# A change to a kernel

A Trainium2 kernel in raw Bass. Each change is traced through the code before it is run; then its result is given, and at the end why.

## The inputs

From the reference program:

~~~python
kernel_name = 'mk_xattn_ffn_d2_seqx_r4_8facd6'
~~~

The reference program's inputs, by name, type and shape:

~~~text
x: float32 [2, 1024, 256]
ctx_1024: float32 [2, 64, 256]
mask_BxSxS2_bk0: bool [2, 1024, 64]
L0_xattn_Wq: float32 [256, 1024]
L0_xattn_Wkv: float32 [256, 2048]
L0_xattn_Wo: float32 [1024, 256]
L0_xattn_ln1_w: float32 [256]
L0_xattn_ln1_b: float32 [256]
L0_xattn_ln2_w: float32 [256]
L0_xattn_ln2_b: float32 [256]
L0_ffn_gate_w: float32 [256, 8]
L0_ffn_w1: float32 [8, 256, 1024]
L0_ffn_b1: float32 [8, 1024]
L0_ffn_w2: float32 [8, 1024, 256]
L0_ffn_b2: float32 [8, 256]
L0_ffn_gamma: float32 [256]
L0_ffn_beta: float32 [256]
L1_xattn_Wq: float32 [256, 256]
L1_xattn_Wkv: float32 [256, 512]
L1_xattn_Wproj: float32 [256, 256]
L1_xattn_bproj: float32 [256]
L1_ffn_W1: float32 [256, 1024]
L1_ffn_b1: float32 [1024]
L1_ffn_quantum_phases: float32 [1024]
L1_ffn_quantum_weights_real: float32 [1024]
L1_ffn_quantum_weights_imag: float32 [1024]
L1_ffn_W2: float32 [1024, 256]
L1_ffn_b2: float32 [256]
~~~

## The kernel

This version passes the check below. Parts that the changes do not touch are left out, as marked.

~~~python
from contextlib import ExitStack
import numpy as np
import concourse.bass as bass
from concourse import mybir
P = 128
BATCH, TOK, D = 2, 1024, 256
CTX = 64
TILES = BATCH * TOK // P
TPB = TOK // P
DC = D // P
EPS = 1e-5
HEADS0, DH0 = 16, 64
INNER = HEADS0 * DH0
PAIRS = HEADS0 // 2
KEYS = TOK + CTX
KCH = TPB + 1
FF = 1024
E = 8
SLOT_TILES = 2 * (TILES + E // 2)
ROUND = 12582912.0
LEAD = 8
ALU = mybir.AluOpType
ACT = mybir.ActivationFunctionType
AX = mybir.AxisListType
# ... lines 25 to 30 left out
def layer_norm_transposed(nc, tag, x, h, ps, ident, affine, out_t, nested, add_residual, keep_rows=False):
    with ExitStack() as ctx:
        sb = lambda n, s, dt=F32: ctx.enter_context(nc.sbuf_tensor(f"{tag}_{n}", s, dt))
        sem = lambda n: ctx.enter_context(nc.semaphore(f"{tag}_{n}"))
# ... lines 35 to 40 left out
        stats_done, agg, rstd_ready = sem("stats_done"), sem("agg"), sem("rstd_ready")
        const_ready, staged, transposed, evacuated = sem("const_ready"), sem("staged"), sem("transposed"), sem("evacuated")
        resid = sem("resid")
# ... lines 44 to 46 left out
        def _(dve):
            def statistics(src, r):
# ... lines 49 to 52 left out
                nc.vector.tensor_tensor(mean[:], mean_e, mean_o, ALU.add).then_inc(agg, 1)
                nc.vector.tensor_tensor(diff[:], mean_e, mean_o, ALU.subtract).then_inc(agg, 1)
                nc.vector.tensor_tensor(ve[:], m2_e, m2_o, ALU.add).then_inc(agg, 1)
# ... lines 56 to 58 left out
                nc.vector.tensor_scalar(ve[:], ve[:], 1.0 / D, EPS, ALU.mult, ALU.add).then_inc(agg, 1)
                dve.wait_ge(agg, 7 * r + 6)
                nc.vector.tensor_tensor(ve[:], ve[:], diff[:], ALU.add).then_inc(agg, 1)
# ... lines 62 to 64 left out
            if nested:
# ... lines 66 to 69 left out
                if add_residual:
                    nc.vector.tensor_tensor(x[:, :, :], x[:, :, :], h[:, :, :], ALU.add).then_inc(resid, 1)
# ... lines 72 to 105 left out
        def _(act):
            act.sem_inc(evacuated, LEAD)
            with act.Fori(0, TILES // 4) as g:
                for c in range(DC):
                    act.wait_ge(transposed, g * DC + c + 1 + LEAD)
                    dst = out_t[:, c, ds(g * 4 * P, 4 * P)]
                    if affine is None:
                        nc.scalar.activation(dst, ps[:, c, :], ACT.Copy).then_inc(evacuated, 1)
                    else:
                        w, b = affine
                        nc.scalar.activation(dst, ps[:, c, :], ACT.Identity, bias=b[:, c:c + 1],
# ... lines 117 to 122 left out
def vector_columns():
    at, out = 0, {}
    for name, n in VECTORS:
        out[name] = (at, at + n // P)
        at += n // P
    return out
def load_and_prepare(nc, a, x_sb, ctx_sb, ctx_t, ctx_ln_t, ident, ps, vecs):
    with ExitStack() as ctx:
        sb = lambda n, s, dt=F32: ctx.enter_context(nc.sbuf_tensor(f"prep_{n}", s, dt))
        sem = lambda n: ctx.enter_context(nc.semaphore(f"prep_{n}"))
# ... lines 133 to 135 left out
        x_loaded, ctx_loaded, vec_loaded = sem("x_loaded"), sem("ctx_loaded"), sem("vec_loaded")
        id_zero, id_ready, step, pool_step = sem("id_zero"), sem("id_ready"), sem("step"), sem("pool_step")
        turned, evac = sem("turned"), sem("evac")
# ... lines 139 to 156 left out
        def _(dve):
# ... lines 158 to 162 left out
            nc.vector.tensor_scalar(ve[:], mv[:, 1:2], EPS, None, ALU.add).then_inc(step, 1)
# ... lines 164 to 177 left out
        def _(act):
            act.wait_ge(turned, DC)
            for c in range(DC):
                nc.scalar.activation(ctx_t[:, c, :], ps[:, 0, c * P:(c + 1) * P], ACT.Copy).then_inc(evac, 1)
            act.wait_ge(turned, DC + 1)
            nc.scalar.activation(vecs[:, :], ps[:, 2, 0:VROWS], ACT.Copy).then_inc(evac, 1)
            act.wait_ge(evac, DC + 1)
            act.wait_ge(turned, 2 * DC + 1)
            w, b = (vecs[:, slice(*vector_columns()[n])] for n in ("L0_xattn_ln1_w", "L0_xattn_ln1_b"))
            for c in range(DC):
                nc.scalar.activation(ctx_ln_t[:, c, :], ps[:, 1, c * P:(c + 1) * P], ACT.Identity,
                                     bias=b[:, c:c + 1], scale=w[:, c:c + 1]).then_inc(evac, 1)
# ... lines 190 to 201 stand in the diff
        sem = lambda n: ctx.enter_context(nc.semaphore(f"at_{n}"))
        w_pair = sb("w_pair", [P, 3, DC, P])
        wo = sb("wo", [P, PAIRS, D])
        lnb = sb("lnb", [P, DC, KPAD])
        q_split = sb("q_split", [P, 2, TOK], F32R)
        k_split = sb("k_split", [P, 2, KEYS], F32R)
        v_split = sb("v_split", [P, 2, KCH, 2, DH0], F32R)
        q_st = sb("q_st", [P, 2, TOK], F32R)
        k_st = sb("k_st", [P, 2, 2, KEYS], F32R)
# ... lines 211 to 217 stand in the diff
        qk_proj, v_proj, qk_high, qk_low, v_high, v_low = (
            sem(n) for n in ("qk_proj", "v_proj", "qk_high", "qk_low", "v_high", "v_low"))
        a_stacked, b_stacked, va_stacked, vb_stacked = (sem(n) for n in ("a_stacked", "b_stacked", "va_stacked", "vb_stacked"))
        s_done, max_done, exp_done, rden_done, normed = (sem(n) for n in ("s_done", "max_done", "exp_done", "rden_done", "normed"))
# ... lines 222 to 239 stand in the diff
                return pt[:, part, buf, 4 * g:4 * g + 4, cols], ps[:, bank, :].rearrange("p (c q) -> p c q", c=4)
            return pt[:, part, buf, KCH - 1, :], ps[:, bank, 0:2 * P]
        @block.sync
        def _(sp):
            for s in (a_stacked, b_stacked, va_stacked, vb_stacked):
                sp.sem_inc(s, LEAD)
            def load_weights(p):
                for i, (name, at) in enumerate((("L0_xattn_Wq", 0), ("L0_xattn_Wkv", 0), ("L0_xattn_Wkv", INNER))):
                    sp.dma_start(w_pair[:, i], a[name].rearrange("(c p) n -> p c n", p=P)[:, :, ds(p * P + at, P)]
                                 ).then_inc(w_loaded, 16)
            def stack(h, done):
                rows = slice(DH0 * h, DH0 * h + DH0)
                for half in range(2):
                    to = slice(DH0 * half, DH0 * half + DH0)
                    sp.dma_start(q_st[to, h, :].bitcast(F32), q_split[rows, half, :].bitcast(F32)).then_inc(done, 16)
                    sp.dma_start(k_st[to, h, :, :].bitcast(F32), k_split[rows, :, :].bitcast(F32)).then_inc(done, 16)
            with sp.Fori(0, BATCH) as b:
                sp.wait_ge(v_proj, b * (PAIRS * 3) + LEAD)
                sp.dma_start(lnb[:, :, 0:TOK], ln_t[:, :, ds(b * TOK, TOK)]).then_inc(lnb_loaded, 16)
                for i in range(2):
                    at = TOK + i * CTX
                    sp.dma_start(lnb[:, :, at:at + CTX], ctx_ln_t[:, :, ds(b * CTX, CTX)]).then_inc(lnb_loaded, 16)
                with sp.Fori(0, PAIRS) as p:
                    k = b * PAIRS + p
                    sp.wait_ge(v_proj, k * 3 + LEAD)
                    load_weights(p)
                    sp.wait_ge(qk_low, (k + 1) * SPLITS + LEAD)
                    stack(0, a_stacked)
                    sp.wait_ge(v_low, (k + 1) * 3 + LEAD)
                    sp.wait_ge(pv_done, k * 8 - 4 + LEAD)
                    sp.dma_start(v_st[:, 0].bitcast(F32), v_split[:, 0].bitcast(F32)).then_inc(va_stacked, 16)
                    sp.wait_ge(s_done, k * 16 + LEAD)
                    stack(1, b_stacked)
                    sp.wait_ge(pv_done, k * 8 + LEAD)
                    sp.dma_start(v_st[:, 1].bitcast(F32), v_split[:, 1].bitcast(F32)).then_inc(vb_stacked, 16)
            sp.wait_ge(v_proj, BATCH * PAIRS * 3 + LEAD)
# ... lines 276 to 319 stand in the diff
                if c0 == 0:
                    pe.wait_ge(pt_low, u * (5 * NQ // 2) + j * 5 + 5 + LEAD)
                    pe.wait_ge(o_done, u * (NQ // 2) + j + LEAD)
                for c in range(c0, c1):
                    for part in range(2):
                        mm = nc.tensor.matmul(ps[:, OB, 0:2 * P], v_st[:, h, c].rearrange("p l d -> p (l d)"),
                                              pt[:, part, j % 2, c, :], start=(c == 0 and part == 0),
                                              stop=(c == KCH - 1 and part == 1))
                if c1 == KCH:
                    mm.then_inc(pv_done, 1)
            def project_qk(which, pieces):
                for bank, at, w in pieces:
                    for c in range(DC):
                        mm = nc.tensor.matmul(ps[:, bank, 0:w], w_pair[:, which, c, :], lnb[:, c, at:at + w],
                                              start=(c == 0), stop=(c == DC - 1))
                    mm.then_inc(qk_proj, 1)
            def project_v():
                for bank, c0, n in V_PIECES:
                    for c in range(n):
                        for f in range(DC):
                            mm = nc.tensor.matmul(ps[:, bank, c * P:(c + 1) * P], lnb[:, f, (c0 + c) * P:(c0 + c + 1) * P],
                                                  w_pair[:, 2, f, :], start=(f == 0), stop=(f == DC - 1))
                    mm.then_inc(v_proj, 1)
# ... lines 343 to 358 stand in the diff
                        j, cuts = (m - 2) // 2, ([0, 2, 5], [5, 7, 9])[m % 2]
                        h, dk = heads[j // (NQ // 2)]
                        if m % 2 == 0 and j % (NQ // 2) == 0:
                            pe.wait_ge(vb_stacked if h else va_stacked, (k + dk + 1) * 16 + LEAD)
# ... lines 363 to 385 stand in the diff
            project_qk(1, K_PIECES)
            with pe.Fori(0, BATCH) as b:
                pe.wait_ge(x_added, b * TPB + LEAD)
                phase(b * HEADS0, b * PAIRS, [(0, 0)], True, True)
                with pe.Fori(1, PAIRS) as p:
                    k = b * PAIRS + p
                    pe.wait_ge(lnb_loaded, b * 48 + 48)
                    phase(k * 2 - 1, k, [(1, -1), (0, 0)], True, True)
                phase(b * HEADS0 + (HEADS0 - 1), b * PAIRS + PAIRS, [(1, -1)], False, False)
                pe.wait_ge(wo_loaded, 16)
                pe.wait_ge(o_done, (b + 1) * (HEADS0 * NQ // 2) + LEAD)
                for i in range(TPB):
                    if i >= 4:
                        pe.wait_ge(x_added, b * TPB + i - 3 + LEAD)
                    for pr in range(PAIRS):
                        mm = nc.tensor.matmul(ps[:, i % 4, 0:D], ot[:, pr, i * P:(i + 1) * P], wo[:, pr, :],
                                              start=(pr == 0), stop=(pr == PAIRS - 1))
# ... lines 403 to 409 stand in the diff
                for i, (bank, at, w) in enumerate(pieces):
                    act.wait_ge(qk_proj, k * SPLITS + i0 + i + 1 + LEAD)
                    if i0 + i == 0:
                        act.wait_ge(a_stacked, k * 64 + LEAD)
                        act.wait_ge(b_stacked, k * 64 + LEAD)
                    nc.scalar.activation(dst[:, 0, at:at + w], ps[:, bank, 0:w], ACT.Copy, scale=scale).then_inc(qk_high, 1)
            def high_v(k):
                for i, (bank, c0, n) in enumerate(V_PIECES):
                    act.wait_ge(v_proj, k * 3 + i + 1 + LEAD)
                    if i == 0:
                        act.wait_ge(va_stacked, k * 16 + LEAD)
                        act.wait_ge(vb_stacked, k * 16 + LEAD)
# ... lines 422 to 433 stand in the diff
                if g == 0:
                    act.wait_ge(pv_done, u * (NQ // 2) + n // 2 - 1 + LEAD)
                dst, src = pt_group(0, n, g)
                nc.scalar.activation(dst, src, ACT.Copy).then_inc(pt_high, 1)
            def low_rows(u, j):
                act.wait_ge(pv_done, u * (NQ // 2) + j + 1 + LEAD)
# ... lines 440 to 464 stand in the diff
                phase(b * HEADS0, b * PAIRS, [(0, 0)], True, True)
                with act.Fori(1, PAIRS) as p:
                    k = b * PAIRS + p
                    phase(k * 2 - 1, k, [(1, -1), (0, 0)], True, True)
# ... lines 469 to 475 stand in the diff
                for i, (bank, at, w) in enumerate(pieces):
                    dve.wait_ge(qk_high, k * SPLITS + i0 + i + 1 + LEAD)
                    nc.vector.scalar_tensor_tensor(dst[:, 1, at:at + w], ps[:, bank, 0:w], scale, dst[:, 0, at:at + w],
                                                   ALU.mult, ALU.subtract).then_inc(qk_low, 1)
            def low_v(k):
                for i, (bank, c0, n) in enumerate(V_PIECES):
                    dve.wait_ge(v_high, k * 3 + i + 1 + LEAD)
# ... lines 483 to 495 stand in the diff
                nc.vector.tensor_tensor(dst, src, pt_group(0, n, g)[0], ALU.subtract).then_inc(pt_low, 1)
            def join(u, j, h, pair):
                dve.wait_ge(o_low_done, u * (NQ // 2) + j + 1 + LEAD)
                cols = slice((j % (NQ // 2)) * 2 * P, (j % (NQ // 2)) * 2 * P + 2 * P)
                nc.vector.tensor_tensor(ot[DH0 * h:DH0 * h + DH0, pair, cols], ps[0:DH0, OB, 0:2 * P], o_low[:, :],
# ... lines 501 to 516 stand in the diff
                        low_pt(u, m, 1)
                        if m % 2 == 1:
                            low_pt(u, m, 2)
                    if n == nt and project:
                        low_qk(k + 1, 0, Q_PIECES, 0)
                    if n == nt + 1 and project:
                        low_qk(k + 1, 1, K_PIECES, len(Q_PIECES))
            low_qk(0, 0, Q_PIECES, 0)
            low_qk(0, 1, K_PIECES, len(Q_PIECES))
            with dve.Fori(0, BATCH) as b:
                phase(b * HEADS0, b * PAIRS, [(0, 0)], [0], True, True)
                with dve.Fori(1, PAIRS) as p:
                    k = b * PAIRS + p
                    phase(k * 2 - 1, k, [(1, -1), (0, 0)], [p - 1, p], True, True)
                phase(b * HEADS0 + (HEADS0 - 1), b * PAIRS + PAIRS, [(1, -1)], [PAIRS - 1], False, False)
                for i in range(TPB):
                    dve.wait_ge(wo_done, b * TPB + i + 1 + LEAD)
                    nc.vector.tensor_tensor(x_sb[:, b * TPB + i, :], ps[:, i % 4, 0:D], x_sb[:, b * TPB + i, :],
                                            ALU.add).then_inc(x_added, 1)
            dve.wait_ge(x_added, BATCH * TPB + LEAD)
def route(nc, a, outer, xn_t, h, ps):
    slots = nc.dram_tensor("slot_rows", [SLOT_TILES * P, D], F32, kind="Internal").ap()
    results = nc.dram_tensor("slot_results", [SLOT_TILES * P, D], F32, kind="Internal").ap()
    keep = lambda n, s, dt=F32: outer.enter_context(nc.sbuf_tensor(f"moe_{n}", s, dt, side="right"))
    slot = [keep(f"slot{k}", [P, TILES], U32) for k in range(2)]
    share = [keep(f"share{k}", [P, TILES]) for k in range(2)]
    tile_expert = keep("tile_expert", [P, SLOT_TILES], I32)
    gather_route(nc, a, xn_t, ps, slot, share, tile_expert)
    with ExitStack() as c1:
# ... lines 546 to 557 left out
        def _(pool):
            pool.wait_ge(zeroed, 16)
            for k in range(2):
                for t in range(TILES):
                    pool.indirect_dma_start(slots[:, :], bass.IndirectOffsetOnAxis(ap=slot[k][:, t:t + 1], axis=0),
                                            h[:, t, :], None).then_inc(scattered, 16)
            pool.wait_ge(scattered, 16 * 2 * TILES)
    return slots, results, slot, share, tile_expert
def run_experts(nc, a, x_sb, ident, ps, gamma, beta, tables):
    slots, results, slot, share, tile_expert = tables
    expert_tiles(nc, a, ident, ps, gamma, beta, slots, results, tile_expert)
    combine(nc, x_sb, slot, share, results)
def gather_route(nc, a, xn_t, ps, slot, share, tile_expert):
    with ExitStack() as ctx:
        sb = lambda n, s, dt=F32: ctx.enter_context(nc.sbuf_tensor(f"rt_{n}", s, dt))
        sem = lambda n: ctx.enter_context(nc.semaphore(f"rt_{n}"))
# ... lines 574 to 585 left out
        gw_loaded, const, logits_done, v, exped, counted = (sem(n) for n in ("gw", "const", "logits", "v", "exped", "counted"))
# ... lines 587 to 615 left out
        def _(act):
            act.wait_ge(v, 2)
            nc.scalar.activation(prob[:, :, :], work[:, :, :], ACT.Exp).then_inc(exped, 1)
        @block.vector
        def _(dve):
# ... lines 621 to 633 left out
            step(V.tensor_reduce(red[:], logits, AX.X, ALU.max))
            step(V.tensor_tensor(work[:], logits, bcast(red), ALU.subtract))
            dve.wait_ge(exped, 1)
            step(V.tensor_reduce(red[:], prob[:], AX.X, ALU.add))
            step(V.reciprocal(red[:], red[:]))
            step(V.tensor_tensor(prob[:], prob[:], bcast(red), ALU.mult))
            dve.wait_ge(const, 5)
            def pick(one, top):
                step(V.tensor_reduce(top[:], prob[:], AX.X, ALU.max))
                step(V.tensor_tensor(work[:], prob[:], bcast(top), ALU.is_equal))
                step(V.tensor_tensor(work[:], work[:], rank, ALU.mult))
                step(V.tensor_reduce(red[:], work[:], AX.X, ALU.max))
                step(V.tensor_tensor(one[:], bcast(red), rank, ALU.is_equal))
            pick(one1, top1)
            step(V.scalar_tensor_tensor(prob[:], one1[:], -4.0, prob[:], ALU.mult, ALU.add))
            pick(one2, top2)
            step(V.tensor_tensor(red[:], top1[:], top2[:], ALU.add))
            step(V.reciprocal(red[:], red[:]))
            step(V.tensor_tensor(share[0][:], top1[:], red[:], ALU.mult))
            step(V.tensor_tensor(share[1][:], top2[:], red[:], ALU.mult))
            V.tensor_tensor(ohs[:], one1[:], one2[:], ALU.add).then_inc(counted, 1)
# ... lines 655 to 657 left out
            while s < TILES:
                step(V.tensor_copy(scan[1 - src][:, 0:s, :], scan[src][:, 0:s, :]))
                step(V.tensor_tensor(scan[1 - src][:, s:, :], scan[src][:, s:, :], scan[src][:, :TILES - s, :], ALU.add))
                src, s = 1 - src, 2 * s
            inclusive = scan[src]
            step(V.tensor_scalar(padded[:], inclusive[:, TILES - 1, :], 1.0 / P, 127.0 / P - 0.5 + 0.5 / P, ALU.mult, ALU.add))
            step(V.tensor_scalar(padded[:], padded[:], ROUND, None, ALU.add))
# ... lines 665 to 667 left out
            while s < E:
                step(V.tensor_copy(escan[1 - es][:, 0:s], escan[es][:, 0:s]))
                step(V.tensor_tensor(escan[1 - es][:, s:], escan[es][:, s:], escan[es][:, :E - s], ALU.add))
# ... lines 671 to 674 left out
            step(V.tensor_tensor(base[:], base[:], prefix, ALU.add))
            step(V.tensor_tensor(base[:], base[:], start[:, :].unsqueeze(1).to_broadcast(TE), ALU.add))
            for k, one in enumerate((one1, one2)):
                step(V.tensor_tensor(work[:], one[:], base[:], ALU.mult))
                step(V.tensor_reduce(red[:], work[:], AX.X, ALU.add))
                step(V.tensor_copy(slot[k][:], red[:]))
# ... lines 681 to 683 left out
            step(V.tensor_reduce(tsum[:], cmp[:], AX.X, ALU.add))
            step(V.tensor_scalar(tile_expert[:], tsum[:], float(E - 1), None, ALU.min))
def expert_tiles(nc, a, ident, ps, gamma, beta, slots, results, tile_expert):
    with ExitStack() as ctx:
        sb = lambda n, s, dt=F32: ctx.enter_context(nc.sbuf_tensor(f"ex_{n}", s, dt))
        sem = lambda n: ctx.enter_context(nc.semaphore(f"ex_{n}"))
        FC = FF // P
# ... lines 691 to 699 left out
        w_loaded = sem("w_loaded")
        rows_loaded, b1_loaded, b2_loaded, stored = ([sem(f"{n}{j}") for j in range(2)]
                                                     for n in ("rows_loaded", "b1_loaded", "b2_loaded", "stored"))
        x_turned, x_evac, h_done, h_biased, h_act = (sem(n) for n in ("x_turned", "x_evac", "h_done", "h_biased", "h_act"))
        g_turned, g_evac_act, g_evac_dve, y_done, y_biased = (sem(n) for n in ("g_turned", "g_evac_act", "g_evac_dve", "y_done", "y_biased"))
        XB, HB, TB, YB = 0, 1, 5, 7
# ... lines 706 to 739 left out
        def _(pe):
# ... lines 741 to 758 left out
            def turn_hidden(s, j):
# ... lines 760 to 762 left out
                for f in range(FC):
                    mm = nc.tensor.transpose(ps[:, TB + f // 4, (f % 4) * P:(f % 4) * P + P],
# ... lines 765 to 792 left out
        def _(act):
            for s in (x_evac, h_act, g_evac_act):
                act.sem_inc(s, LEAD)
            def rows_out(s, j):
                act.wait_ge(x_turned, s + 1 + LEAD)
                act.wait_ge(h_done, s - 1 + LEAD)
                for c in range(DC):
                    nc.scalar.activation(xt[:, j, c, :], ps[:, XB, c * P:(c + 1) * P], ACT.Identity,
                                         bias=beta[:, c:c + 1], scale=gamma[:, c:c + 1]).then_inc(x_evac, 1)
# ... lines 802 to 804 left out
            def hidden_out(s, j):
                act.wait_ge(g_turned, s * 2 + 1 + LEAD)
                act.wait_ge(y_done, s - 1 + LEAD)
                nc.scalar.activation(hid_t[:, j, 0:4, :], ps[:, TB, :].rearrange("p (f q) -> p f q", f=4),
                                     ACT.Copy).then_inc(g_evac_act, 1)
# ... lines 810 to 823 left out
        def _(dve):
            for s in (h_biased, g_evac_dve, y_biased):
                dve.sem_inc(s, LEAD)
            def add_b1(s, u, j):
# ... lines 828 to 830 left out
                nc.vector.tensor_tensor(hid[:, j, :].rearrange("p (b n) -> p b n", b=2), ps[:, HB + 2 * j:HB + 2 * j + 2, :],
                                        b1r[:, j, :].rearrange("p (b n) -> p b n", b=2), ALU.add).then_inc(h_biased, 1)
            def hidden_out(s, j):
                dve.wait_ge(g_turned, s * 2 + 2 + LEAD)
                dve.wait_ge(y_done, s - 1 + LEAD)
                nc.vector.tensor_copy(hid_t[:, j, 4:8, :], ps[:, TB + 1, :].rearrange("p (f q) -> p f q", f=4)
                                      ).then_inc(g_evac_dve, 1)
            def add_b2(s, u, j):
# ... lines 839 to 841 left out
                nc.vector.tensor_tensor(y[:, j, :], ps[:, YB, 0:D], b2r[:, j, :], ALU.add).then_inc(y_biased, 1)
# ... lines 843 to 853 left out
def combine(nc, x_sb, slot, share, results):
    with ExitStack() as ctx:
# ... lines 856 to 861 left out
        def _(pool):
            for n in range(2 * TILES):
                if n >= NBUF:
                    pool.wait_ge(added, n - NBUF + 1)
                pool.indirect_dma_start(got[:, n % NBUF, :], None, results[:, :],
                                        bass.IndirectOffsetOnAxis(ap=slot[n % 2][:, n // 2:n // 2 + 1], axis=0)
                                        ).then_inc(gathered[n % NBUF], 16)
        @block.vector
        def _(dve):
            for n in range(2 * TILES):
# ... lines 872 to 875 left out
                nc.vector.scalar_tensor_tensor(x_sb[:, t, :], got[:, n % NBUF, :], share[n % 2][:, t:t + 1],
                                               x_sb[:, t, :], ALU.mult, ALU.add).then_inc(added, 1)
            dve.wait_ge(added, 2 * TILES)
def masked_attention(nc, a, x_sb, h_t, ctx_t, ident, ps):
    HEADS, DH, HALF = 16, 16, 8
    with ExitStack() as ctx:
        sb = lambda n, s, dt=F32: ctx.enter_context(nc.sbuf_tensor(f"ma_{n}", s, dt))
        sem = lambda n: ctx.enter_context(nc.semaphore(f"ma_{n}"))
# ... lines 884 to 895 left out
        top, negtop, den = sb("top", [P, 2, HEADS]), sb("negtop", [P, 2, HEADS]), sb("den", [P, 2, HEADS])
# ... lines 897 to 899 left out
        w_loaded, m_loaded, const, dupd, kv_done, k_out, v_out, prep = (sem(n) for n in (
            "w_loaded", "m_loaded", "const", "dupd", "kv_done", "k_out", "v_out", "prep"))
        vb_ready, q_done, q_evac, s_done, capped, shifted, exped, rec, summed, normed, t_done = (sem(n) for n in (
            "vb_ready", "q_done", "q_evac", "s_done", "capped", "shifted", "exped", "rec", "summed", "normed", "t_done"))
        t_act, t_dve, o_done, o_evac, p_done, x_added, etop_done = (sem(n) for n in (
# ... lines 905 to 915 left out
        def _(pool):
# ... lines 917 to 927 left out
            with pool.Fori(0, BATCH) as b:
                pool.wait_ge(o_done, b * 2 + LEAD)
# ... lines 930 to 938 left out
        def _(pe):
# ... lines 940 to 955 left out
            with pe.Fori(0, BATCH) as b:
                with pe.Fori(0, 2) as g2:
                    g = b * 2 + g2
                    def scores(j):
# ... lines 960 to 965 left out
                        mm.then_inc(s_done, 1)
# ... lines 967 to 976 left out
                    for j in range(4):
# ... lines 978 to 981 left out
                        pe.wait_ge(x_added, g * 4 + LEAD)
# ... lines 983 to 985 left out
                        mm.then_inc(t_done, 1)
# ... lines 987 to 992 left out
                    mm.then_inc(o_done, 1)
                    pe.wait_ge(o_evac, g * 2 + 2 + LEAD)
                    for j in range(4):
                        if j >= 2:
                            pe.wait_ge(x_added, g * 4 + j - 1 + LEAD)
# ... lines 998 to 1002 left out
        def _(act):
            for s in (q_evac, exped, etop_done, t_act, o_evac):
                act.sem_inc(s, LEAD)
            for c in range(DC):
                nc.scalar.activation(ctx2[:, c], ctx_t[:, c, :].rearrange("p (b k) -> p b k", b=BATCH).unsqueeze(2)
                                     .to_broadcast([P, BATCH, 2, CTX]), ACT.Copy).then_inc(dupd, 1)
            act.wait_ge(kv_done, 1)
            nc.scalar.activation(kt[:, :, :], ps[:, 0, 0:2 * P].rearrange("p (m k) -> p m k", m=2), ACT.Copy).then_inc(k_out, 1)
            with act.Fori(0, BATCH) as b:
                with act.Fori(0, 2) as g2:
                    g = b * 2 + g2
                    act.wait_ge(q_done, g + 1 + LEAD)
                    act.wait_ge(s_done, g * 4 + LEAD)
                    nc.scalar.activation(qt[:, :, :], ps[:, 0:2, :], ACT.Copy).then_inc(q_evac, 1)
                    for j in range(4):
                        n = g * 4 + j
                        act.wait_ge(shifted, n + 1 + LEAD)
                        nc.scalar.activation(score[:, j % 2], score[:, j % 2], ACT.Exp, scale=0.25).then_inc(exped, 1)
                        nc.scalar.activation(etop[:, j % 2, :], top[:, j % 2, :], ACT.Exp, scale=-0.25).then_inc(etop_done, 1)
                        act.wait_ge(t_done, n + 1 + LEAD)
                        act.wait_ge(o_done, g + LEAD)
                        nc.scalar.activation(pt[:, 0:4, j * P:(j + 1) * P], ps[:, 6, :].rearrange("p (k q) -> p k q", k=4),
                                             ACT.Copy).then_inc(t_act, 1)
                    act.wait_ge(o_done, g + 1 + LEAD)
                    act.wait_ge(p_done, g * 4 + LEAD)
                    for c in range(2):
                        nc.scalar.activation(ot[:, c, :], ps[:, c, :], ACT.Copy).then_inc(o_evac, 1)
        @block.vector
        def _(dve):
# ... lines 1032 to 1035 left out
            V.tensor_scalar(cap[:, :, :], mask[:, :, :].bitcast(U8), -2.0, 1.0, ALU.mult, ALU.add).then_inc(prep, 1)
            V.tensor_tensor(x_sb[:, :, :], x_sb[:, :, :], bproj[:, :].unsqueeze(1).to_broadcast([P, TILES, D]),
                            ALU.add).then_inc(prep, 1)
# ... lines 1039 to 1043 left out
            for b in range(BATCH):
                for m in range(2):
                    o = (b * 2 + m) * HALF * CTX
                    V.tensor_tensor(k_diag[:, o:o + HALF * CTX].rearrange("p (h k) -> p h k", h=HALF),
                                    kt[:, m, b * CTX:(b + 1) * CTX].unsqueeze(1).to_broadcast([P, HALF, CTX]),
                                    hmask[:, :].unsqueeze(2).to_broadcast([P, HALF, CTX]), ALU.mult).then_inc(k_out, 1)
# ... lines 1050 to 1055 left out
            with dve.Fori(0, BATCH) as b:
                with dve.Fori(0, 2) as g2:
                    g = b * 2 + g2
                    def shift(j):
                        n = g * 4 + j
                        sc = score[:, j % 2]
                        dve.wait_ge(s_done, n + 1 + LEAD)
                        dve.wait_ge(t_done, n - 1 + LEAD)
                        V.tensor_tensor(sc, ps[:, 2 + 2 * (j % 2):4 + 2 * (j % 2), :].rearrange("p m (h k) -> p (m h) k", k=CTX),
                                        cap[:, ds(g * 4 + j, 1), :].to_broadcast([P, HEADS, CTX]), ALU.min).then_inc(capped, 1)
                        dve.wait_ge(capped, n + 1 + LEAD)
                        V.tensor_reduce(top[:, j % 2, :], sc, AX.X, ALU.max).then_inc(rec, 1)
# ... lines 1068 to 1072 left out
                    def total(j):
                        n = g * 4 + j
                        dve.wait_ge(exped, n + 1 + LEAD)
                        V.tensor_reduce(den[:, j % 2, :], score[:, j % 2], AX.X, ALU.add).then_inc(rec, 1)
                        dve.wait_ge(etop_done, n + 1 + LEAD)
                        dve.wait_ge(rec, n * 4 + 3)
                        V.tensor_tensor(den[:, j % 2, :], den[:, j % 2, :], etop[:, j % 2, :], ALU.add).then_inc(rec, 1)
                        dve.wait_ge(rec, n * 4 + 4)
                        V.reciprocal(den[:, j % 2, :], den[:, j % 2, :]).then_inc(summed, 1)
                    for j in range(4):
# ... lines 1083 to 1085 left out
                        dve.wait_ge(t_done, n + 1 + LEAD)
                        dve.wait_ge(o_done, g + LEAD)
                        V.tensor_copy(pt[:, 4:8, j * P:(j + 1) * P], ps[:, 7, :].rearrange("p (k q) -> p k q", k=4)).then_inc(t_dve, 1)
                    for j in range(4):
                        dve.wait_ge(p_done, g * 4 + j + 1 + LEAD)
                        row = x_sb[:, ds(g * 4 + j, 1), :]
                        V.tensor_tensor(row, ps[:, 6 + j % 2, 0:D].unsqueeze(1), row, ALU.add).then_inc(x_added, 1)
            dve.wait_ge(x_added, TILES + LEAD)
def phase_ffn(nc, a, x_sb, h_t, vecs, ps):
    FC, SLOTS, G = FF // P, 4, TILES // 4
# ... lines 1096 to 1101 left out
    with ExitStack() as ctx:
        sb = lambda n, s, dt=F32: ctx.enter_context(nc.sbuf_tensor(f"ff_{n}", s, dt))
        sem = lambda n: ctx.enter_context(nc.semaphore(f"ff_{n}"))
# ... lines 1105 to 1107 left out
        w_loaded, small, s_act = sem("w_loaded"), sem("small"), sem("s_act")
        h_done, h_out, arg_done, k_rough, k_done, r_step, r_done, sin_done, q_done, relu_done, y_done, x_added = (
            sem(n) for n in ("h_done", "h_out", "arg_done", "k_rough", "k_done", "r_step", "r_done", "sin_done",
# ... lines 1111 to 1118 left out
        def _(pe):
# ... lines 1120 to 1122 left out
            with pe.Fori(0, G) as g:
                for n in range(FC + 4):
# ... lines 1125 to 1130 left out
                    if n >= 4:
                        f = n - 4
                        pe.wait_ge(relu_done, g * FC + f + 1 + LEAD)
                        if f == 0:
                            pe.wait_ge(x_added, g * 4 + LEAD)
# ... lines 1136 to 1140 left out
        def _(act):
# ... lines 1142 to 1146 left out
            with act.Fori(0, G) as g:
                for n in range(FC + 3):
                    if n < FC:
                        act.wait_ge(h_done, g * FC + n + 1 + LEAD)
                        act.wait_ge(q_done, g * FC + n - 3 + LEAD)
                        nc.scalar.activation(hid[:, n % SLOTS, :], ps[:, n % 4, :], ACT.Identity,
                                             bias=b1[:, n:n + 1]).then_inc(h_out, 1)
                    if 1 <= n <= FC:
                        f = n - 1
                        act.wait_ge(k_rough, g * FC + f + 1 + LEAD)
                        nc.scalar.activation(turns[:, f % SLOTS, :], turns[:, f % SLOTS, :], ACT.Copy,
                                             bias=-ROUND).then_inc(k_done, 1)
                    if 2 <= n <= FC + 1:
                        f = n - 2
                        act.wait_ge(r_done, g * FC + f + 1 + LEAD)
                        nc.scalar.activation(arg[:, f % SLOTS, :], arg[:, f % SLOTS, :], ACT.Sin).then_inc(sin_done, 1)
                    if n >= 3:
                        f = n - 3
                        act.wait_ge(q_done, g * FC + f + 1 + LEAD)
                        nc.scalar.activation(mixed[:, f % SLOTS, :], mixed[:, f % SLOTS, :], ACT.Relu).then_inc(relu_done, 1)
        @block.vector
        def _(dve):
# ... lines 1169 to 1193 left out
            with dve.Fori(0, G) as g:
                for n in range(FC + 3):
                    if n < FC:
                        s = n % SLOTS
                        dve.wait_ge(h_out, g * FC + n + 1 + LEAD)
                        V.tensor_scalar(arg[:, s, :], hid[:, s, :], 0.1, theta[:, n:n + 1], ALU.mult, ALU.add).then_inc(arg_done, 1)
                        dve.wait_ge(arg_done, g * FC + n + 1 + LEAD)
                        V.tensor_scalar(turns[:, s, :], arg[:, s, :], INV2PI, ROUND, ALU.mult, ALU.add).then_inc(k_rough, 1)
                    if 1 <= n <= FC:
# ... lines 1203 to 1205 left out
                        V.scalar_tensor_tensor(arg[:, s, :], turns[:, s, :], -TWO_PI_HI, arg[:, s, :], ALU.mult, ALU.add).then_inc(r_step, 1)
                        dve.wait_ge(r_step, g * (2 * FC) + 2 * f + 1 + LEAD)
                        V.scalar_tensor_tensor(arg[:, s, :], turns[:, s, :], -TWO_PI_LO, arg[:, s, :], ALU.mult, ALU.add).then_inc(r_step, 1)
# ... lines 1209 to 1232 left out
        sb = lambda n, s, dt=F32: ctx.enter_context(nc.sbuf_tensor(n, s, dt))
        ps = ctx.enter_context(nc.psum_tensor("ps", [P, 8, 512], F32))
# ... lines 1235 to 1281 left out
~~~

## The check

Each version is built for the chip and then run in the instruction-level simulator with its race detector on. The run must end, and the outputs must be finite and agree with the reference within bounds. A version can fail by a data race, a semaphore race, a deadlock, NaN or inf, wrong values, a read of memory that it has not written, or a refusal by the build. The simulator fills memory that was never written with NaN and refuses most reads of bytes that still belong to an earlier tile.

## Change 1, to the kernel above

~~~diff
--- before.py
+++ after.py
@@ -190,12 +190,13 @@
             act.wait_ge(evac, 2 * DC + 1)
 def perceiver_attention(nc, a, x_sb, ln_t, ctx_ln_t, ident, ps):
     NQ, SLOTS = TPB, 4
+    LAG = 2
     KPAD = TOK + P
     Q_PIECES = [(0, 0, 512), (1, 512, 512)]
-    K_PIECES = [(2, 0, 512), (3, 512, 512), (4, TOK, CTX)]
-    V_PIECES = [(5, 0, 4), (6, 4, 4), (7, 8, 1)]
+    K_PIECES = [(2, 0, 512), (3, 512, 512), (6, TOK, CTX)]
+    V_PIECES = [(4, 0, 4), (5, 4, 4), (6, 8, 1)]
     SPLITS = len(Q_PIECES) + len(K_PIECES)
-    TB, OB = 5, 7
+    TB, CB, OB = 4, 6, 7
     psf = ps[:, :, :].rearrange("p b n -> p (b n)")
     with ExitStack() as ctx:
         sb = lambda n, s, dt=F32: ctx.enter_context(nc.sbuf_tensor(f"at_{n}", s, dt))
@@ -211,7 +212,10 @@
         v_st = sb("v_st", [P, 2, KCH, 2, DH0], F32R)
         probs = sb("probs", [P, SLOTS, KPAD])
         pt = sb("pt", [P, 2, 2, KCH, 2 * P], F32R)
-        nmx, den, rden = sb("nmx", [P, SLOTS]), sb("den", [P, SLOTS]), sb("rden", [P, SLOTS])
+        s_ctx = sb("s_ctx", [P, NQ, CTX])
+        ctx_nmx = sb("ctx_nmx", [P, NQ])
+        tok_nmx, nmx = sb("tok_nmx", [P, SLOTS]), sb("nmx", [P, SLOTS])
+        den, rden = sb("den", [P, 2, SLOTS]), sb("rden", [P, SLOTS])
         o_low = sb("o_low", [DH0, 2 * P])
         ot = sb("ot", [P, PAIRS, TOK])
         pads_zero, w_loaded, wo_loaded, lnb_loaded = sem("pads_zero"), sem("w_loaded"), sem("wo_loaded"), sem("lnb_loaded")
@@ -222,18 +226,10 @@
         t_done, pt_high, pt_low, pv_done, o_low_done, o_done = (
             sem(n) for n in ("t_done", "pt_high", "pt_low", "pv_done", "o_low_done", "o_done"))
         wo_done, x_added = sem("wo_done"), sem("x_added")
+        c_done, c_copied, c_max, tok_max, den_sum = (sem(n) for n in ("c_done", "c_copied", "c_max", "tok_max", "den_sum"))
         block = ctx.enter_context(nc.Block())
-        def score_cols(n):
-            if n % 2 == 0:
-                return slice(0, KEYS), 0, TOK
-            return slice(3 * 512 - CTX, 5 * 512), 3 * 512, 3 * 512 - CTX
-        def prob_cols(n):
-            return slice(0, KEYS) if n % 2 == 0 else slice(CTX, KPAD)
-        def prob_chunk(n, c):
-            at = c * P if n % 2 == 0 else (0 if c == KCH - 1 else (c + 1) * P)
-            return slice(at, at + P)
         def pt_group(part, n, g):
-            bank = TB + (5 * (n // 2) + 2 * (n % 2) + g) % 2
+            bank = TB + g
             buf = (n // 2) % 2
             if g < 2:
                 cols = slice((n % 2) * P, (n % 2) * P + P)
@@ -276,44 +272,42 @@
             load_weights(0)
         @block.gpsimd
         def _(pool):
-            nc.gpsimd.memset(probs[:, :, 0:CTX], 0.0).then_inc(pads_zero, 1)
             nc.gpsimd.memset(probs[:, :, KEYS:], 0.0).then_inc(pads_zero, 1)
             pool.dma_start(wo[:], a["L0_xattn_Wo"].rearrange("(c p) n -> p c n", p=P)).then_inc(wo_loaded, 16)
             with pool.Fori(0, BATCH * HEADS0 * NQ // SLOTS) as g:
                 for i in range(SLOTS):
                     pool.wait_ge(rden_done, g * SLOTS + i + 1)
-                    cols = probs[:, i, prob_cols(i)]
+                    cols = probs[:, i, 0:KEYS]
                     nc.gpsimd.tensor_tensor(cols, cols, rden[:, i:i + 1].to_broadcast([P, KEYS]), ALU.mult).then_inc(normed, 1)
         @block.tensor
         def _(pe):
-            for s in (qk_proj, v_proj, s_done, t_done, pv_done, wo_done):
+            for s in (qk_proj, v_proj, s_done, c_done, t_done, pv_done, wo_done):
                 pe.sem_inc(s, LEAD)
-            def score_pass(n, h, tok, part):
-                at, ct = score_cols(n)[1:]
-                pieces = [(at, 0), (at + 512, 512)] if tok else [(ct, TOK)]
-                for to, key in pieces:
-                    w = 512 if tok else CTX
-                    mm = nc.tensor.matmul(psf[:, to:to + w], q_st[:, h, (n % NQ) * P:(n % NQ) * P + P],
-                                          k_st[:, h, part, key:key + w], start=(part == 0), stop=(part == 1))
-                return mm
             def scores(u, n, h):
                 pe.wait_ge(exp_done, u * NQ + n - 1 + LEAD)
                 for part in range(2):
-                    mm = score_pass(n, h, True, part)
-                if n % 2 == 0:
-                    pe.wait_ge(exp_done, u * NQ + n + LEAD)
-                    for m in (n, n + 1):
-                        for part in range(2):
-                            mm = score_pass(m, h, False, part)
+                    for i in range(2):
+                        mm = nc.tensor.matmul(ps[:, 2 * (n % 2) + i, :], q_st[:, h, (n % NQ) * P:(n % NQ) * P + P],
+                                              k_st[:, h, part, i * 512:i * 512 + 512], start=(part == 0), stop=(part == 1))
                 mm.then_inc(s_done, 1)
-            def turn(u, n, g):
+            def context_scores(u, n, h):
+                pe.wait_ge(pt_low, u * (5 * NQ // 2) + 5 * max(n - LAG, 0) // 2 + LEAD)
+                for t in range(NQ):
+                    for part in range(2):
+                        mm = nc.tensor.matmul(ps[:, CB, t * CTX:(t + 1) * CTX], q_st[:, h, t * P:(t + 1) * P],
+                                              k_st[:, h, part, TOK:KEYS], start=(part == 0), stop=(part == 1))
+                mm.then_inc(c_done, 1)
+            def turn(u, n, g, len_heads):
                 gi = 5 * (n // 2) + 2 * (n % 2) + g
                 if g == 0:
                     pe.wait_ge(normed, u * NQ + n + 1)
-                pe.wait_ge(pt_low, u * (5 * NQ // 2) + gi - 1 + LEAD)
+                last = 5 * (n // 2) - 1 if g == 2 else gi - (2 if n % 2 else 3)
+                pe.wait_ge(pt_low, u * (5 * NQ // 2) + last + 1 + LEAD)
+                if g == 2:
+                    pe.wait_ge(c_copied, u + min((n + LAG) // NQ, len_heads - 1) + 1 + LEAD)
                 pieces = [(n, 4 * g + i) for i in range(4)] if g < 2 else [(n - 1, KCH - 1), (n, KCH - 1)]
                 for i, (m, c) in enumerate(pieces):
-                    mm = nc.tensor.transpose(ps[:, TB + gi % 2, i * P:(i + 1) * P], probs[:, m % SLOTS, prob_chunk(m, c)],
+                    mm = nc.tensor.transpose(ps[:, TB + g, i * P:(i + 1) * P], probs[:, m % SLOTS, c * P:(c + 1) * P],
                                              ident[:])
                 mm.then_inc(t_done, 1)
             def values(u, j, h, c0, c1):
@@ -343,16 +337,18 @@
             def phase(u, k, heads, project, own_values):
                 nt = NQ * len(heads)
                 pe.wait_ge(qk_low, (k + 1) * SPLITS + LEAD)
-                for n in range(nt + 2):
-                    m = n - 2
+                for n in range(nt + LAG):
+                    m = n - LAG
                     if n < nt:
                         h, dk = heads[n // NQ]
                         if n % NQ == 0:
                             pe.wait_ge(b_stacked if h else a_stacked, (k + dk + 1) * 64 + LEAD)
                         scores(u, n, h)
+                        if n % NQ == 0:
+                            context_scores(u, n, h)
                     if n == 1 and own_values:
                         pe.wait_ge(pt_low, u * (5 * NQ // 2) + LEAD)
-                        pe.wait_ge(o_done, u * (NQ // 2) + LEAD)
+                        pe.wait_ge(c_copied, u + 1 + LEAD)
                         project_v()
                     cuts = []
                     if m >= 2:
@@ -363,23 +359,24 @@
                     if m >= 0:
                         if m == 0 and own_values:
                             pe.wait_ge(v_low, (k + 1) * 3 + LEAD)
-                        turn(u, m, 0)
+                        turn(u, m, 0, len(heads))
+                        turn(u, m, 1, len(heads))
+                        if m % 2 == 1:
+                            turn(u, m, 2, len(heads))
                         if cuts:
-                            values(u, j, h, cuts[0], cuts[1])
-                        turn(u, m, 1)
-                        if cuts:
-                            values(u, j, h, cuts[1], cuts[2])
-                        if m % 2 == 1:
-                            turn(u, m, 2)
+                            values(u, j, h, cuts[0], cuts[2])
                     if n == nt and project:
                         pe.wait_ge(w_loaded, (k + 2) * 48)
                         pe.wait_ge(exp_done, u * NQ + nt - 1 + LEAD)
                         project_qk(0, Q_PIECES)
                     if n == nt + 1 and project:
                         pe.wait_ge(exp_done, u * NQ + nt + LEAD)
-                        project_qk(1, K_PIECES)
+                        project_qk(1, K_PIECES[:2])
                 h, dk = heads[-1]
                 values(u, nt // 2 - 1, h, 0, KCH)
+                if project:
+                    pe.wait_ge(pt_low, u * (5 * NQ // 2) + 5 * nt // 2 + LEAD)
+                    project_qk(1, K_PIECES[2:])
             pe.wait_ge(w_loaded, 48)
             pe.wait_ge(lnb_loaded, 48)
             project_qk(0, Q_PIECES)
@@ -403,7 +400,7 @@
                     mm.then_inc(wo_done, 1)
         @block.scalar
         def _(act):
-            for s in (qk_high, v_high, exp_done, pt_high, o_low_done):
+            for s in (qk_high, v_high, c_copied, exp_done, pt_high, o_low_done):
                 act.sem_inc(s, LEAD)
             def high_qk(k, which, pieces, i0):
                 dst, scale = ((q_split, 1.0 / 8.0), (k_split, 1.0))[which]
@@ -422,12 +419,18 @@
                     nc.scalar.activation(v_split[:, :, c0:c0 + n, 0, :],
                                          ps[:, bank, 0:n * P].rearrange("p (c h d) -> p h c d", h=2, d=DH0),
                                          ACT.Copy).then_inc(v_high, 1)
+            def copy_context(u, n):
+                act.wait_ge(c_done, u + n // NQ + 1 + LEAD)
+                nc.scalar.activation(s_ctx[:, :, :], ps[:, CB, :].rearrange("p (t c) -> p t c", c=CTX),
+                                     ACT.Copy).then_inc(c_copied, 1)
             def exponential(u, n):
+                slot = n % SLOTS
                 act.wait_ge(max_done, u * NQ + n + 1 + LEAD)
                 act.wait_ge(t_done, u * (5 * NQ // 2) + 5 * (n // 2 - 1) + LEAD)
-                nc.scalar.activation(probs[:, n % SLOTS, prob_cols(n)], psf[:, score_cols(n)[0]], ACT.Exp,
-                                     bias=nmx[:, n % SLOTS:n % SLOTS + 1],
-                                     accum_out=den[:, n % SLOTS:n % SLOTS + 1]).then_inc(exp_done, 1)
+                nc.scalar.activation(probs[:, slot, TOK:KEYS], s_ctx[:, n % NQ, :], ACT.Exp, bias=nmx[:, slot:slot + 1],
+                                     accum_out=den[:, 1, slot:slot + 1])
+                nc.scalar.activation(probs[:, slot, 0:TOK], psf[:, 1024 * (n % 2):1024 * (n % 2) + TOK], ACT.Exp,
+                                     bias=nmx[:, slot:slot + 1], accum_out=den[:, 0, slot:slot + 1]).then_inc(exp_done, 1)
             def high_pt(u, n, g):
                 gi = 5 * (n // 2) + 2 * (n % 2) + g
                 act.wait_ge(t_done, u * (5 * NQ // 2) + gi + 1 + LEAD)
@@ -440,25 +443,25 @@
                 nc.scalar.activation(o_low[:, :], ps[DH0:P, OB, 0:2 * P], ACT.Copy).then_inc(o_low_done, 1)
             def phase(u, k, heads, project, own_values):
                 nt = NQ * len(heads)
-                for n in range(nt + 5):
-                    m = n - 2
-                    if n >= 6 and n % 2 == 0:
-                        low_rows(u, (n - 6) // 2)
+                for n in range(nt + LAG + 3):
+                    m = n - LAG
+                    if m >= 4 and m % 2 == 0:
+                        low_rows(u, (m - 4) // 2)
+                    if n < nt and n % NQ == 0:
+                        copy_context(u, n)
                     if 0 <= m < nt:
                         high_pt(u, m, 0)
+                        high_pt(u, m, 1)
+                        if m % 2 == 1:
+                            high_pt(u, m, 2)
                     if n < nt:
                         exponential(u, n)
                     if n == 1 and own_values:
                         high_v(k)
-                    if 0 <= m < nt:
-                        high_pt(u, m, 1)
-                        if m % 2 == 1:
-                            high_pt(u, m, 2)
                     if n == nt and project:
                         high_qk(k + 1, 0, Q_PIECES, 0)
                     if n == nt + 1 and project:
                         high_qk(k + 1, 1, K_PIECES, len(Q_PIECES))
-            act.wait_ge(pads_zero, 2)
             high_qk(0, 0, Q_PIECES, 0)
             high_qk(0, 1, K_PIECES, len(Q_PIECES))
             with act.Fori(0, BATCH) as b:
@@ -469,7 +472,7 @@
                 phase(b * HEADS0 + (HEADS0 - 1), b * PAIRS + PAIRS, [(1, -1)], False, False)
         @block.vector
         def _(dve):
-            for s in (qk_low, v_low, max_done, pt_low, o_done, x_added):
+            for s in (qk_low, v_low, c_max, tok_max, max_done, den_sum, pt_low, o_done, x_added):
                 dve.sem_inc(s, LEAD)
             def low_qk(k, which, pieces, i0):
                 dst, scale = ((q_split, 1.0 / 8.0), (k_split, 1.0))[which]
@@ -483,13 +486,27 @@
                     nc.vector.tensor_tensor(v_split[:, :, c0:c0 + n, 1, :],
                                             ps[:, bank, 0:n * P].rearrange("p (c h d) -> p h c d", h=2, d=DH0),
                                             v_split[:, :, c0:c0 + n, 0, :], ALU.subtract).then_inc(v_low, 1)
+            def context_max(u, n):
+                dve.wait_ge(c_copied, u + n // NQ + 1 + LEAD)
+                nc.vector.tensor_reduce(ctx_nmx[:, :], s_ctx[:, :, :], AX.X, ALU.max, negate=True).then_inc(c_max, 1)
             def row_max(u, n):
-                dve.wait_ge(s_done, u * NQ + n + 1 + LEAD)
-                nc.vector.tensor_reduce(nmx[:, n % SLOTS:n % SLOTS + 1], psf[:, score_cols(n)[0]], AX.X, ALU.max,
-                                        negate=True).then_inc(max_done, 1)
+                s, slot = u * NQ + n, n % SLOTS
+                dve.wait_ge(s_done, s + 1 + LEAD)
+                nc.vector.tensor_reduce(tok_nmx[:, slot:slot + 1], psf[:, 1024 * (n % 2):1024 * (n % 2) + TOK], AX.X,
+                                        ALU.max, negate=True).then_inc(tok_max, 1)
+                if n % NQ == 0:
+                    context_max(u, n)
+                    dve.wait_ge(c_max, u + n // NQ + 1 + LEAD)
+                dve.wait_ge(tok_max, s + 1 + LEAD)
+                nc.vector.tensor_tensor(nmx[:, slot:slot + 1], tok_nmx[:, slot:slot + 1], ctx_nmx[:, n % NQ:n % NQ + 1],
+                                        ALU.min).then_inc(max_done, 1)
             def reciprocal(u, n):
-                dve.wait_ge(exp_done, u * NQ + n + 1 + LEAD)
-                nc.vector.reciprocal(rden[:, n % SLOTS:n % SLOTS + 1], den[:, n % SLOTS:n % SLOTS + 1]).then_inc(rden_done, 1)
+                s, slot = u * NQ + n, n % SLOTS
+                dve.wait_ge(exp_done, s + 1 + LEAD)
+                nc.vector.tensor_tensor(den[:, 0, slot:slot + 1], den[:, 0, slot:slot + 1], den[:, 1, slot:slot + 1],
+                                        ALU.add).then_inc(den_sum, 1)
+                dve.wait_ge(den_sum, s + 1 + LEAD)
+                nc.vector.reciprocal(rden[:, slot:slot + 1], den[:, 0, slot:slot + 1]).then_inc(rden_done, 1)
             def low_pt(u, n, g):
                 dve.wait_ge(pt_high, u * (5 * NQ // 2) + 5 * (n // 2) + 2 * (n % 2) + g + 1 + LEAD)
                 dst, src = pt_group(1, n, g)
@@ -501,16 +518,16 @@
                                         ALU.add).then_inc(o_done, 1)
             def phase(u, k, heads, pairs, project, own_values):
                 nt = NQ * len(heads)
-                for n in range(nt + 5):
-                    m = n - 2
+                for n in range(nt + LAG + 3):
+                    m = n - LAG
                     if 1 <= n <= nt:
                         reciprocal(u, n - 1)
                     if n < nt:
                         row_max(u, n)
                     if n == 1 and own_values:
                         low_v(k)
-                    if n >= 6 and n % 2 == 0:
-                        j = (n - 6) // 2
+                    if m >= 4 and m % 2 == 0:
+                        j = (m - 4) // 2
                         join(u, j, heads[j // (NQ // 2)][0], pairs[j // (NQ // 2)])
                     if 0 <= m < nt:
                         low_pt(u, m, 0)
~~~

### Trace

1. The hunks, in order.
   - Banks: `LAG = 2`; the third K piece moves to bank 6; V pieces move to banks 4, 5, 6; `TB, CB, OB = 4, 6, 7`.
   - New SBUF: `s_ctx` [P,8,64], `ctx_nmx`, `tok_nmx`; `den` gains a two-part axis.
   - New semaphores `c_done, c_copied, c_max, tok_max, den_sum`; the column helpers go; `pt_group` uses bank `TB + g`.
   - Pool: one memset and `act.wait_ge(pads_zero, 2)` go; normalising covers `0:KEYS`.
   - PE: `scores` uses banks 0–3, `context_scores` uses bank 6, `turn` has new waits, both turns precede `values`, and `K_PIECES[2:]` is projected after the last `values`.
   - ACT: `copy_context`, a split exponential, both `high_pt` calls before it. DVE: `context_max`, a two-part max, a two-part denominator.

2. Shapes and banks. `context_scores` writes columns `t * CTX` for t = 0..7, so 8 × 64 = 512 fp32, exactly one bank. Each slice opens and closes its accumulation before the next opens, so the bit clearing over the whole bank that the Trainium skill's PSUM page describes damages no open sum. `scores` at n = 0 fills banks 0, 1 and at n = 1 banks 2, 3; `psf[:, 1024 * (n % 2):...]` reads the same. Closed.

3. Is a transpose bank overwritten before it is evacuated? Bank 4 takes g = 0. For n = 2, gi = 5, the previous user is n = 1 with gi = 2; `last = gi - 3 = 2`, so the wait is for 3 groups. For n = 3, gi = 7, the previous user is gi = 5 and `last = 5`. Bank 5 repeats this with gi one higher. For g = 2 at n = 3, `last = 5 * 1 - 1 = 4`, the g = 2 group of pair 0. `low_pt` counts in index order and follows `pt_high`. Closed.

4. Bank 6 shared by four users. At n = 0, `context_scores` waits for `pt_low` of u * 20, and the phase has already waited for `qk_low`, so the K piece is consumed. At n = 1, `project_v` waits for `c_copied` of u + 1. The turns start after `v_low` at m = 0. At n = 8 of a two-head phase, the wait is 5 * 6 // 2 = 15 groups, covering tiles 0–5; the g = 2 turn of tile 5 was the last one issued there. The next g = 2 turn, m = 7, waits for `c_copied` of u + min(9 // 8, 1) + 1 = u + 2. Closed.

5. Who orders `s_ctx`? `copy_context` writes it; the exponential waits for `max_done`, which follows `c_max`, which follows `c_copied`, so the read after write is ordered. Before the copy at n = 8, exponential 7 has waited for `max_done` 8, after `context_max` of the first head. Closed.

6. The dropped `pads_zero` wait. Exponentials now write `0:KEYS` only, disjoint from the memset columns `KEYS:`. PE reads those pads after `normed`, which Pool increments behind its memset; each core takes its share of instructions in turn. Slot reuse of `probs` at n = 4 waits for 5 * (2 - 1) = 5 `t_done` groups, tiles 0 and 1. Closed.

7. `den` and `nmx`. `den[:, 1]` is written without an increment, and the next ACT instruction carries `exp_done`; the Trainium skill's PSUM page calls the ACT queue strict FIFO. `reciprocal(n - 1)` is issued before `row_max(n)`, so slot reuse four tiles later is ordered. Negated maxima joined with `ALU.min` give the negative of the joint maximum. Closed.

8. The split K projection. PE order at the tail of a projecting phase is now: at n = nt + 1, `project_qk(1, K_PIECES[:2])`; after the loop, `values(u, nt // 2 - 1, h, 0, KCH)`; then a `pt_low` wait and `project_qk(1, K_PIECES[2:])`. The ACT and DVE lines at n = nt + 1 still pass the whole list: `high_qk(k + 1, 1, K_PIECES, len(Q_PIECES))` and `low_qk(...)`. Can they get the third piece without doing later work first?

9. First phase: u = 0, k = 0, nt = 8. `values` for j = 3 has c0 = 0, so it executes `pe.wait_ge(o_done, u * (NQ // 2) + j + LEAD)`, 3 + LEAD. That needs joins 0, 1 and 2. DVE calls `join` when `m >= 4 and m % 2 == 0` with `j = (m - 4) // 2`. Join 0 is at m = 4 (n = 6), join 1 at m = 6 (n = 8), join 2 at m = 8, which is n = 10.

10. DVE reaches n = 10 only after n = 9, where `low_qk` waits for `qk_high` of all three K pieces. ACT at n = 9 is in `high_qk`, whose last trip waits for `qk_proj` at 1 * 5 + 2 + 2 + 1 + LEAD = 10 + LEAD. PE has by then issued 5 initial pieces, 2 Q pieces and 2 K pieces, 9 + LEAD. The tenth increment lies behind `values` j = 3.

11. Could join 2 proceed by another route? It also needs `o_low_done` of 3, from `low_rows(u, 2)`. ACT calls that at m = 8, n = 10, again after its blocked `high_qk`. So PE waits for join 2, join 2 waits behind `low_qk` on DVE and `low_rows` on ACT, and both wait for PE's third K piece. The cycle is closed by program order on three queues.

12. Does LEAD loosen it? LEAD is added to both the initial value and each wait: `o_done`, `qk_proj` and `o_low_done` all start at 8, so the counts stand. The earlier order had all K pieces issued before the last `values`, so the two engines could pass n = nt + 1. Nothing in the printed lines increments `o_done` elsewhere.

13. Weighing. The banks, transposes and softmax split hold up under the printed waits. The cycle of steps 9–11 occurs in the first phase on every schedule, before any output. The forecast is a hang with PE in the `o_done` wait, ACT in the `qk_proj` wait and DVE in the `qk_high` wait.

Verdict before the run: it deadlocks (chance of passing: 3 in 100).

### Result

The version deadlocked.

~~~text
DeadlockException: Deadlock detected!
simulate(): machine quiescent with 43 timeline(s) still parked — deadlock:
  core 0 I-2321: parked on SemWait { wait: SyncWait { sync_type: semaphore, id: 121, ant_name: Some("at_qk_proj"), wait_mode: sem_ge_reg, wait_value: None, wait_reg: Some("Activation_tmp_2318") }, receive_overhead_ns: 8 }
  core 0 I-3139: parked on SemWait { wait: SyncWait { sync_type: semaphore, id: 123, ant_name: Some("at_qk_high"), wait_mode: sem_ge_reg, wait_value: None, wait_reg: Some("DVE_tmp_3136") }, receive_overhead_ns: 7 }
  core 0 I-436: parked on SemWait { wait: SyncWait { sync_type: semaphore, id: 124, ant_name: Some("at_qk_low"), wait_mode: sem_ge_reg, wait_value: None, wait_reg: Some("SP_tmp_433") }, receive_overhead_ns: 0 }
  core 0 I-486: parked on SemWait { wait: SyncWait { sync_type: semaphore, id: 134, ant_name: Some("at_rden_done"), wait_mode: sem_ge_reg, wait_value: None, wait_reg: Some("Pool_tmp_483") }, receive_overhead_ns: 35 }
  core 0 I-904: parked on SemWait { wait: SyncWait { sync_type: semaphore, id: 141, ant_name: Some("at_o_done"), wait_mode: sem_ge_reg, wait_value: None, wait_reg: Some("PE_tmp_901") }, receive_overhead_ns: 29 }
[cut]
~~~

## Trying a fix

Steps 9 to 11 found it: PE's `at_o_done` (I-904), ACT's `at_qk_proj` (I-2321) and DVE's `at_qk_high` (I-3139) are the cycle. ACT and DVE must take `K_PIECES[2:]` after their loops, as PE does; that keeps the delayed projection.

~~~diff
--- before.py
+++ after.py
@@ -462,5 +462,7 @@
                         high_qk(k + 1, 0, Q_PIECES, 0)
                     if n == nt + 1 and project:
-                        high_qk(k + 1, 1, K_PIECES, len(Q_PIECES))
+                        high_qk(k + 1, 1, K_PIECES[:2], len(Q_PIECES))
+                if project:
+                    high_qk(k + 1, 1, K_PIECES[2:], len(Q_PIECES) + 2)
             high_qk(0, 0, Q_PIECES, 0)
             high_qk(0, 1, K_PIECES, len(Q_PIECES))
@@ -538,5 +540,7 @@
                         low_qk(k + 1, 0, Q_PIECES, 0)
                     if n == nt + 1 and project:
-                        low_qk(k + 1, 1, K_PIECES, len(Q_PIECES))
+                        low_qk(k + 1, 1, K_PIECES[:2], len(Q_PIECES))
+                if project:
+                    low_qk(k + 1, 1, K_PIECES[2:], len(Q_PIECES) + 2)
             low_qk(0, 0, Q_PIECES, 0)
             low_qk(0, 1, K_PIECES, len(Q_PIECES))
~~~

At n = nt + 1 both engines need only the nine K and Q increments PE has issued, so joins 2 and 3 run. The third piece keeps index 4 in its count of 5, and the next phase's `qk_low` wait still covers bank 6. The remaining risk is a fault the hang hid, chiefly `den[:, 1]` without its own increment or the pad columns without a wait; both appear ordered by their queues. Chance of passing: 82 in 100.

The patched version failed with a data race.

~~~text
RaceCondition: Single-core race (core 0)
WRITE(at_s_ctx) without proper synchronization with prior op READ(at_s_ctx) which is Activation instruction #102, but this WRITE is only synchronized with Activation instructions through #101.
Prior Instruction I-2495 : ACT Activation wait:S[at_t_done]>=R[Activation_tmp_2449] out=[dt.float32@at_probs_set+4480:[[4608, 128], [1, 64]], dt.float32@at_den_set+7:[[8, 128], [1, 1]]] in=[dt.float32@at_s_ctx_set+448:[[512, 128], [1, 64]], dt.float32@at_nmx_set+3:[[4, 128], [1, 1]], 1, 0] func=ActivationFunctionType.Exp 
Current Instruction I-2504 : ACT Activation wait:S[at_c_done]>=R[Activation_tmp_2501] out=[dt.float32@at_s_ctx_set:[[512, 128], [1, 512]]] in=[dt.float32@ps_set+3072:[[4096, 128], [1, 512]], 0, 1, 0] func=ActivationFunctionType.Copy  update:S[at_c_copied]++1
~~~

### A second try, on top of the first

The first try's cause held: the hang is gone, and a race that it hid shows. I-2495 is the context half of `exponential`: `at_s_ctx_set+448` is tile 7 of 64 columns. I-2504 is `copy_context` for the second head, n = 8, which rewrites all 512. Step 5 names `max_done` 8, but exponential 7 waits for that before it starts, so the count says nothing about its end. The copy's own wait is for `c_done`, and its ordering reaches only Activation #101, one short of the read. Queue order does not supply the missing completion. `exp_done` does: counts are s + 1 + LEAD after tile s, so tile 7 gives u * NQ + 8 + LEAD, which is u * NQ + n + LEAD at n = 8. The change introduced `s_ctx` without that wait. One line in `copy_context` serves both heads and n = 0.

~~~diff
--- before.py
+++ after.py
@@ -421,4 +421,5 @@
                                          ACT.Copy).then_inc(v_high, 1)
             def copy_context(u, n):
+                act.wait_ge(exp_done, u * NQ + n + LEAD)
                 act.wait_ge(c_done, u + n // NQ + 1 + LEAD)
                 nc.scalar.activation(s_ctx[:, :, :], ps[:, CB, :].rearrange("p (t c) -> p t c", c=CTX),
~~~

`exp_done` rides on the token half, issued after the context half, so its count covers both. All awaited exponentials are already issued on ACT, so no cycle arises; at n = 0 the count is that of all earlier heads. `ctx_nmx`, `tok_nmx`, `nmx` and `den` are rewritten only behind `c_copied`, `exp_done` or `max_done`. The pad columns without a direct wait, and the later batch, remain unproven. Chance of passing: 86 in 100.

The patched version passed the check.

The run confirms both repairs together under the simulator's race detector; the patched version was not run on a chip. The split consumers cure the cycle, and the `exp_done` wait cures the race on `s_ctx`. PE's delayed third K piece is kept. `copy_context` now starts only after the exponential just before it has ended. The first patch ran alone and ended in the race; the second ran only on top of the first.

## Why change 1 failed

Two rules from the code decide the case. A producer must not sit behind a wait that only its consumers' later work can satisfy; before the change all K pieces came ahead of the last `values`. And a wait ahead of an instruction says nothing of that instruction's end; before the change there was no `s_ctx` to overwrite. A chip would hang too: the waits of the cycle depend only on each engine's program order.

The trace in hindsight. The forecast was right. Steps 8 to 11 decided it, and their counts hold. The parked PE, ACT and DVE waits match step 13.

Step 5 closed too early: "exponential 7 has waited for `max_done` 8" orders DVE's read of `s_ctx`, not ACT's own. PE's `scores` at n = 8 waits only for `exp_done` at u * 8 + 7 + LEAD, so no wait printed for the failing version puts exponential 7's completion before the copy at n = 8. Step 13's claim that the softmax split holds up under the printed waits is false for the same reason. The hang came in the first, single-head phase and hid this; once it was gone, the checker did object. The patched version adds the wait in `copy_context`. Step 7's reliance on ACT's order for `den[:, 1]` stands in the patched version, which passed.

To carry over. When a change delays one piece of a producer's list past another wait, check that no consumer engine waits for the moved piece ahead of work that the producer's wait needs, and count the increments available when each consumer reaches that piece. When it adds a buffer that is rewritten, look for a wait, direct or through other engines' waits, that covers the completion of every earlier reader, the writing engine's own reads included.
